# A change to a kernel

A Trainium2 kernel in Tile. Each change is traced through the code before it is run; then its result is given, and at the end why.

## The inputs

The reference program's inputs, by name, type and shape:

~~~text
L0_attn_x: float32 [8, 256, 128]
L0_attn_in_w: float32 [256, 128]
L0_attn_in_b: float32 [256]
L0_attn_conv_w: float32 [256, 1, 4]
L0_attn_conv_b: float32 [256]
L0_attn_xp_w: float32 [32, 256]
L0_attn_xp_b: float32 [32]
L0_attn_out_w: float32 [128, 16]
L0_attn_out_b: float32 [128]
L0_ffn_w1_w: float32 [512, 128]
L0_ffn_w1_s: float32 [512]
L0_ffn_w2_w: float32 [512, 128]
L0_ffn_w2_s: float32 [512]
L0_ffn_h1_w: float32 [512, 512]
L0_ffn_h1_s: float32 [512]
L0_ffn_h2_w: float32 [512, 512]
L0_ffn_h2_s: float32 [512]
L0_ffn_w3_w: float32 [128, 512]
L0_ffn_w3_s: float32 [128]
L1_attn_wq: float32 [128, 1024]
L1_attn_wk: float32 [128, 1024]
L1_attn_wv: float32 [128, 1024]
L1_attn_wo: float32 [1024, 128]
L1_attn_W1: float32 [16, 64, 64]
L1_attn_b1: float32 [16, 1, 64]
L1_attn_theta: float32 [16, 64, 1]
L1_attn_theta_bias: float32 [16, 1, 1]
L1_attn_alpha: float32 [64]
L1_attn_gamma: float32 [16, 1, 64]
L1_attn_beta: float32 [16, 1, 64]
L1_ffn_gate_w: float32 [8, 128]
L1_ffn_gate_b: float32 [8]
L1_ffn_w1: float32 [8, 128, 512]
L1_ffn_b1: float32 [8, 512]
L1_ffn_w2: float32 [8, 512, 128]
L1_ffn_b2: float32 [8, 128]
L1_ffn_sw1: float32 [128, 512]
L1_ffn_sb1: float32 [512]
L1_ffn_sw2: float32 [512, 128]
L1_ffn_sb2: float32 [128]
~~~

## The kernel

This version passes the check below. Parts that the changes do not touch are left out, as marked.

~~~python
from contextlib import ExitStack
import numpy as np
import concourse.bacc as bacc
import concourse.bass as bass
import concourse.tile as tile
from concourse import mybir
from concourse._compat import with_exitstack
from concourse.bass_utils import run_bass_kernel_spmd
from concourse.masks import make_identity
F32 = mybir.dt.float32
AF = mybir.ActivationFunctionType
ALU = mybir.AluOpType
AX = mybir.AxisListType
P = 128
B, S, D = 8, 256, 128
NS = 16
DI = 256
FF = 512
NX = 3 * NS
H, HD, K = 16, 64, 64
HH = H // 2
NCH = S // K
NBP = B // 2
HC = H * HD
E = 8
NE = E + 1
TB = NBP * P
NT = NCH * NBP
NJ = 2 * B * S // P + E - 1
GJ = 3
NG = NJ // GJ
CAP = B * S + P
NXG = E * CAP + (NJ - 2 * B * S // P) * P
ROW = D + 2
SLOTS = (5, 2, 1, 4, 0, 3)
EARLY, ROUTE = 6, 5
AT_SILU, AT_SILU_1, AT_XP = 7, 10, 11
FFN = ((0, 2), (1, 11), (2, 16), (3, 3), (4, 4))
SHARED = ((4, 3), (5, 4), (14, 4), (15, 2), (16, 3))
ROUTED = ((6, 5), (7, 4), (8, 6), (9, 5), (10, 4), (11, 6), (12, 5), (13, 3), (14, 2))
RESULTS = ((15, 2), (16, 4), (17, 2))
C_EW2, C_EB1, C_EB2 = FF, 2 * FF, 2 * FF + 4
NEW = C_EB2 + D
I32 = mybir.dt.int32
C_INB, C_CW, C_CB = 0, 2, 10
C_W1S, C_W2S, C_H1S, C_H2S = 12, 16, 20, 24
C_ALPHA, C_INVK, C_XPB = 28, 29, 30
NCOL = C_XPB + 1
R_B1, R_BE = 0, HC
R_G, R_TH = 0, HC
@with_exitstack
def tile_two_layers(ctx: ExitStack, tc: tile.TileContext, t: dict, out: bass.AP):
    nc = tc.nc
    const = ctx.enter_context(tc.tile_pool(name="const", bufs=1))
    small = ctx.enter_context(tc.tile_pool(name="small", bufs=2))
    ps1 = ctx.enter_context(tc.tile_pool(name="ps1", bufs=4, space=bass.MemoryType.PSUM))
    ps2 = ctx.enter_context(tc.tile_pool(name="ps2", bufs=2, space=bass.MemoryType.PSUM))
    side = {}
    side_ctx = ExitStack()
    side["ffn"] = side_ctx.enter_context(tc.tile_pool(name="ffn", bufs=1, side="right"))
    def bank(name):
        return ps1.tile([P, 512], F32, tag="bank", name=name)
    def two_banks(name):
        return ps2.tile([P, 2, 512], F32, tag="two", name=name)
    def resident(name, shape):
        return const.tile(shape, F32, tag=name, name=name)
    def resident_i(name, shape):
        return const.tile(shape, I32, tag=name, name=name)
    def load(name, shape, pool=const):
        sb = pool.tile(shape, F32, tag=name, name=name)
        nc.sync.dma_start(out=sb, in_=t[name])
        return sb
# ... lines 73 to 104 left out
    x1 = [resident(f"x1_{n}", [P, NBP, D]) for n in range(NCH)]
# ... lines 106 to 110 left out
    def transfer(**what):
        ins = nc.gpsimd.indirect_dma_start(**what).ins
        tc.add_manual_dep(
            ins, turn[0].name,
            mybir.DependencyInfo(mybir.DependencyClass.NoSync, mybir.DependencyReason.DATA),
            reason="in turn",
        )
        return ins
    def rsqrt(dst, src, scale, eps, width):
        v = small.tile([P, H], F32, tag="rs_v", name="rs_v")
        nc.gpsimd.tensor_scalar(v[:, :width], src, scale, eps, ALU.mult, ALU.add)
        turn[:] = [nc.gpsimd.tensor_tensor(dst, v[:, :width], neg_half[:, :width], ALU.pow).ins]
    pending = []
    def later(f):
        pending.append(f)
    def flush():
        now, pending[:] = pending[:], []
        for f in now:
            f()
    def flush_all():
        while pending:
            flush()
    def ln_stats(src):
        st = small.tile([P, NBP, 6], F32, tag="ln_st", name="ln_st")
        mv = small.tile([P, NBP, 2], F32, tag="ln_mv", name="ln_mv")
        for i in range(NBP):
            nc.vector.bn_stats(st[:, i, :], src[:, i, :])
        for i in range(NBP):
            nc.vector.bn_aggr(mv[:, i, :], st[:, i, :])
        rstd = small.tile([P, NBP], F32, tag="ln_r", name="ln_r")
        rsqrt(rstd, mv[:, :, 1], 1.0, 1e-5, NBP)
        return mv, rstd
    def ln_apply_T(src, stats, xn, dstT):
        mv, rstd = stats
        pt = bank("ln_pt").rearrange("p (i q) -> p i q", i=NBP)
        for i in range(NBP):
            nc.vector.tensor_scalar(
                xn[:, i, :], src[:, i, :], mv[:, i, 0:1], rstd[:, i : i + 1], ALU.subtract, ALU.mult
            )
            nc.tensor.transpose(pt[:, i, :], xn[:, i, :], ident)
        nc.scalar.copy(dstT, pt)
# ... lines 152 to 157 left out
    def empty_rows(pool):
        rows = pool.tile([P, ROW], F32, tag="empty", name="empty", bufs=1)
        nc.gpsimd.memset(rows, 0.0)
        nc.gpsimd.memset(rows[:, D : D + 1], float(2 * B * S))
        nc.gpsimd.memset(rows[:, D + 1 : ROW], -1.0)
        return rows
    slot = resident_i("slot", [P, NT, 2])
    second = resident("second", [P, NT])
    nc.gpsimd.iota(
        second.bitcast(I32), [[P, NT]], base=B * S, channel_multiplier=1
# ... lines 168 to 174 left out
    ready = []
    def scatter(tt, k, rows):
        ins = transfer(
            out=xg_dram,
            out_offset=bass.IndirectOffsetOnAxis(ap=slot[:, tt, k : k + 1], axis=0),
            in_=rows,
            in_offset=None,
        )
        tc.declare_no_dep(ins, group="scatter", reason="distinct rows")
        tc.add_to_no_dep_group("scatter", ins)
    def ffn_steps(n):
        s = {}
        def first(m):
            if m == 0:
                s["g"] = ffn.tile([P, 4, TB], F32, tag="g", name="g", bufs=2)
# ... lines 190 to 194 left out
            gs = ffn.tile([P, TB], F32, tag="gs", name="gs", bufs=2)
# ... lines 196 to 201 left out
        def hidden(w, c, src, dst, m):
            if m == 0:
                s[dst] = ffn.tile([P, 4, TB], F32, tag="g", name=dst, bufs=2)
            pm = bank("pm")
            for k in range(4):
                nc.tensor.matmul(
                    pm, lhsT=w[:, k, m * P : (m + 1) * P], rhs=s[src][:, k, :],
                    start=(k == 0), stop=(k == 3),
                )
            nc.scalar.activation(s[dst][:, m, :], pm, AF.Gelu, scale=cols[:, c + m : c + m + 1])
        def mix(half):
            if half == 0:
                s["po"] = bank("po0")
            for bp in (2 * half, 2 * half + 1):
                for k in range(4):
                    nc.tensor.matmul(
                        s["po"][:, bp * D : (bp + 1) * D], lhsT=s["g2"][:, k, bp * P : (bp + 1) * P],
                        rhs=w3[:, k, :], start=(bp == 0 and k == 0), stop=False,
                    )
        def join():
            nc.tensor.matmul(
                s["po"], lhsT=ysp[:, n].rearrange("p x k -> p (x k)"),
                rhs=out_w.rearrange("p b d -> p (b d)"), start=False, stop=True,
            )
            later(residual)
        def last():
            mix(1)
            join()
        def residual():
            nc.vector.tensor_tensor(
                x1[n], x1[n], s["po"].rearrange("p (b d) -> p b d", b=NBP), ALU.add
            )
            s["stats"] = ln_stats(x1[n])
            later(norm)
        def norm():
            s["row"] = const.tile([P, NBP, ROW], F32, tag="xn1", name="xn1")
            s["xn"] = s["row"][:, :, 0:D]
            ln_apply_T(x1[n], s["stats"], s["xn"], xnT[n])
            nc.gpsimd.tensor_copy(s["row"][:, :, D], second[:, mine])
            nc.gpsimd.tensor_tensor(x1[n], x1[n], kc[:, None, :].to_broadcast([P, NBP, D]), ALU.add)
            later(gates)
        def gates():
            s["pg"] = bank("pg")[:, : NBP * (E + H)].rearrange("p (b c) -> p b c", b=NBP)
            for bp in range(NBP):
                nc.tensor.matmul(s["pg"][:, bp, :], lhsT=xnT[n][:, bp, :], rhs=gw, start=True, stop=True)
            later(scores)
        def scores():
            sg = small.tile([P, NBP, E + H], F32, tag="sg", name="sg")
            nc.vector.tensor_tensor(
                sg, s["pg"], gb[:, None, :].to_broadcast([P, NBP, E + H]), ALU.add
            )
            nc.scalar.activation(sg, sg, AF.Sigmoid)
            later(lambda: rates(sg))
        def rates(sg):
            nc.vector.tensor_scalar(eta[:, n], sg[:, :, E : E + H], te, None, ALU.mult)
            s["s"] = sg[:, :, 0:E]
            work = const.tile([P, 7, NBP * E], F32, tag="rt", name="rt")
            s["w"] = [work[:, i, :] for i in range(7)]
            choose(0)
            later(lambda: choose(1))
        def t_e(ap):
            return ap.rearrange("p (t e) -> p t e", e=E)
        def e_t(ap):
            return ap.rearrange("p (e t) -> p e t", e=E)
        mine = slice(n * NBP, (n + 1) * NBP)
        def choose(k):
# ... lines 268 to 274 left out
            mr = small.tile([P, NBP], F32, tag="tk_mr", name="tk_mr") if k else s["row"][:, :, D + 1]
# ... lines 276 to 286 left out
        def find_slots():
# ... lines 288 to 297 left out
            slot_f = small.tile([P, NBP, 2], F32, tag="slot_f", name="slot_f")
# ... lines 299 to 313 left out
    with (
        tc.tile_pool(name="l0", bufs=1) as l0, tc.tile_pool(name="l0b", bufs=2) as l0b,
        tc.manual_schedule(engines=by_hand),
    ):
        out_b = l0.tile([P, D], F32, tag="out_b", name="out_b")
# ... lines 319 to 323 left out
        xp_w = l0.tile([P, 2, 64], F32, tag="xp_w", name="xp_w")
# ... lines 325 to 327 left out
        w3s = l0.tile([P, D], F32, tag="w3s", name="w3s")
        nc.sync.dma_start(out=w3s, in_=t["w3s"].partition_broadcast(P))
        out_w = ffn.tile([P, NBP, D], F32, tag="out_w", name="out_w")
# ... lines 331 to 333 left out
        wk = load("wk", [P, HC])
        rows_g = l0.tile([P, 2 * HC], F32, tag="rows_g", name="rows_g")
# ... lines 336 to 340 left out
        wo = load("wo", [P, HH, D])
# ... lines 342 to 347 left out
        hp = [l0b.tile([P, B, S + 3], F32, tag="hp", name="hp") for half in range(2)]
        for half in range(2):
            nc.gpsimd.memset(hp[half][:, :, 0:3], 0.0)
        ysp = ffn.tile([P, NCH, 2, K], F32, tag="ysp", name="ysp")
        nc.gpsimd.memset(ysp, 0.0)
        def layernorm0(n, stats):
            xn = l0b.tile([P, NBP, D], F32, tag="ln_xn", name="ln_xn")
            ln_apply_T(x1[n], stats, xn, xnT[n])
            nc.gpsimd.tensor_tensor(
                x1[n], x1[n], out_b[:, None, :].to_broadcast([P, NBP, D]), ALU.add
            )
        hs = []
        def project_in(half):
            for n in range(NCH):
                ph = bank("ph")
                nc.tensor.matmul(
                    ph, lhsT=in_w[:, half * P : (half + 1) * P], rhs=xnT[n], start=True, stop=True
                )
                nc.scalar.activation(
                    hp[half][:, :, 3 + n * K : 3 + (n + 1) * K],
                    ph.rearrange("p (b k) -> p b k", b=B),
                    AF.Identity,
                    bias=cols[:, C_INB + half : C_INB + half + 1],
                )
        def convolve(half):
            hc = l0.tile([P, B, S], F32, tag=f"hc_{half}", name=f"hc_{half}")
# ... lines 374 to 404 left out
        def behind_convolution(ins):
            tc.add_manual_dep(
                ins.ins, convolved.name,
                mybir.DependencyInfo(mybir.DependencyClass.Sync, mybir.DependencyReason.DATA),
                reason="memory",
            )
        for step in steps[4:AT_SILU]:
# ... lines 412 to 418 left out
        xpT = l0b.tile([P, B, S + 3], F32, tag="hp", name="xpT")
# ... lines 420 to 435 left out
        ab = l0.tile([P, 3, S], F32, tag="ab", name="ab")
        nc.sync.dma_start(
            out=ab, in_=xp_dram.rearrange("x b (s w) t -> (x b s) w t", w=3)
        )
        behind = NXG - E * CAP
        nc.sync.dma_start(
            out=xg_dram[E * CAP :, :].rearrange("(j p) d -> p j d", p=P),
            in_=empty[:, None, :].to_broadcast([P, behind // P, ROW]),
        )
        for step in steps[AT_XP:12]:
# ... lines 446 to 449 left out
        th = rows_g[:, R_TH : R_TH + HC]
        nc.vector.tensor_tensor(th, th, wk, ALU.mult)
        nc.vector.tensor_reduce(
            gw[:, E : E + H], th.rearrange("p (h d) -> p h d", h=H), AX.X, ALU.add
# ... lines 454 to 460 left out
        gam2 = resident("gam2", [P, H, HD])
        behind_convolution(nc.gpsimd.tensor_tensor(wv, wv, wk, ALU.subtract))
        nc.gpsimd.tensor_tensor(wv, wv, rows_g[:, R_G : R_G + HC], ALU.mult)
        behind_convolution(nc.gpsimd.tensor_tensor(gam2, gam, gam, ALU.mult))
        behind_convolution(nc.gpsimd.tensor_tensor(beta, beta, gam, ALU.mult))
        bpad = l0.tile([P, HH, P], F32, tag="bpad", name="bpad")
        behind_convolution(nc.gpsimd.tensor_copy(bpad, headT[:, 1, :].unsqueeze(2).to_broadcast([P, HH, P])))
        B0 = rows_b[:, R_B1 : R_B1 + HC].rearrange("p (h d) -> p h d", h=H)
        def centre(src, groups):
            m = small.tile([P, H], F32, tag="cmean", name="cmean")[:, :groups]
            nc.vector.tensor_reduce(m, src, AX.X, ALU.add)
            nc.vector.tensor_scalar(m, m, 1.0 / HD, None, ALU.mult)
            nc.vector.tensor_tensor(
                src, src, m.unsqueeze(2).to_broadcast([P, groups, HD]), ALU.subtract
            )
        centre(W0, HH)
        centre(B0, H)
        nc.scalar.activation(ab[:, 1], ab[:, 1], AF.Silu)
        nc.scalar.activation(ab[:, 0], ab[:, 0], AF.Exp)
        nc.scalar.activation(ab[:, 0], ab[:, 0], AF.Exp, scale=-1.0)
        nc.vector.tensor_tensor(ab[:, 1], ab[:, 1], ab[:, 2], ALU.mult)
        ys = l0.tile([P, S], F32, tag="ys", name="ys")
        nc.vector.tensor_tensor_scan(ys, ab[:, 0], ab[:, 1], 0.0, ALU.mult, ALU.add)
        for par in range(2):
            q = slice(par * 64, par * 64 + 64)
            nc.vector.tensor_copy(ysp[q, :, par, :], ys[q, :].rearrange("p (n k) -> p n k", n=NCH))
        for step in steps[12:14]:
            step()
        ffn1 = ffn_steps(1)
        pf = bank("pf")
        for hp_ in range(HH):
            nc.tensor.matmul(
                pf[:, 0:D], lhsT=wqT[:, hp_, :], rhs=wo[:, hp_, :], start=(hp_ == 0), stop=(hp_ == HH - 1)
            )
        wqo = resident("wqo", [P, D])
        nc.scalar.copy(wqo, pf[:, 0:D])
        pf2 = bank("pf2")[:, 0:D]
        for hp_ in range(HH):
            nc.tensor.matmul(
                pf2, lhsT=bpad[:, hp_, :], rhs=wo[:, hp_, :], start=(hp_ == 0), stop=(hp_ == HH - 1)
            )
        steps[14]()
        nc.vector.scalar_tensor_tensor(kc, shared_w[:, C_EB2:NEW], 0.1, pf2, ALU.mult, ALU.add)
        flush()
        ffn1[0]()
        nc.vector.tensor_tensor(
            wo, wo, headT[:, 0, :].unsqueeze(2).to_broadcast([P, HH, D]), ALU.mult
        )
        ffn1[1]()
        flush()
        for step in ffn1[2:EARLY]:
            step()
            flush()
        flush_all()
    l1 = ctx.enter_context(tc.tile_pool(name="l1", bufs=1, reuse_waits="tile"))
    l1b = ctx.enter_context(tc.tile_pool(name="l1b", bufs=2, reuse_waits="tile"))
    def open_moe():
        side_ctx.close()
        side["moe"] = ctx.enter_context(tc.tile_pool(name="moe", bufs=2, side="right", reuse_waits="tile"))
# ... lines 520 to 523 left out
    def routing_steps():
        r = {}
        def work(name):
            return side["moe"].tile([P, NEW], F32, tag="ew", name=name, bufs=4)
        def constants():
# ... lines 529 to 536 left out
            r["tiles"] = w[:, 100 : 100 + E]
            r["last"] = w[:, 110 : 110 + E]
            r["row"] = w[:, 120 : 120 + NJ]
            r["first"] = w[:, 160 : 160 + NJ]
            r["past"] = w[:, 200 : 200 + NJ * E].rearrange("p (j e) -> p j e", e=E)
            r["full"] = w[:, 520 : 520 + E * NT].rearrange("p (e t) -> p e t", e=E)
        def tiles():
            n_tiles, last, past = r["tiles"], r["last"], r["past"]
            nc.vector.tensor_copy(taken, free)
            for e in range(E):
                reg = nc.sync.value_load(taken[0:1, e : e + 1], min_val=0, max_val=NXG - P)
                ins = nc.sync.dma_start(out=xg_dram[bass.ds(reg, P), :], in_=r["empty"]).ins
                tc.declare_no_dep(ins, group="scatter", reason="distinct rows")
                tc.add_to_no_dep_group("scatter", ins)
            nc.vector.tensor_tensor(last, free, room, ALU.subtract)
            nc.vector.tensor_tensor(
                r["full"], last.unsqueeze(2).to_broadcast([P, E, NT]),
                r["count128"][:, None, :].to_broadcast([P, E, NT]), ALU.is_gt,
            )
            nc.vector.tensor_reduce(n_tiles, r["full"], AX.X, ALU.add)
            nc.vector.tensor_tensor_scan(last, all_ones[:, 0:E], n_tiles, 0.0, ALU.mult, ALU.add)
            nc.vector.tensor_tensor(
                past, last[:, None, :].to_broadcast([P, NJ, E]),
                r["count"][:, :, None].to_broadcast([P, NJ, E]), ALU.is_le,
            )
# ... lines 562 to 565 left out
        def rows():
            past, first, row = r["past"], r["first"], r["row"]
            nc.vector.tensor_tensor(
                past, past, r["tiles"][:, None, :].to_broadcast([P, NJ, E]), ALU.mult
            )
            nc.vector.tensor_reduce(first, past, AX.X, ALU.add)
            nc.vector.tensor_tensor(first, r["count"], first, ALU.subtract)
            nc.vector.tensor_scalar(first, first, float(P), None, ALU.mult)
            nc.vector.scalar_tensor_tensor(first, row, float(CAP // P), first, ALU.mult, ALU.add)
            nc.vector.tensor_copy(xrow, first)
        def results():
            nc.vector.tensor_scalar(
                tile_rank, r["row"], -1.0 / P, float(E), ALU.mult, ALU.add
            )
            load_first_tiles()
        def weights():
            tot = small.tile([P, NT], F32, tag="tk_tot", name="tk_tot")
            nc.vector.tensor_tensor(tot, wgt[:, :, 0], wgt[:, :, 1], ALU.add)
            nc.vector.tensor_scalar(tot, tot, 1e-6, None, ALU.add)
            nc.vector.reciprocal(tot, tot)
            nc.vector.tensor_tensor(wgt, wgt, tot.unsqueeze(2).to_broadcast([P, NT, 2]), ALU.mult)
        return [constants, tiles, rows, results, weights]
    def shared_steps(n, half):
        held = {}
        pairs = slice(2 * half, 2 * half + 2)
        def first():
            held["hid"] = side["moe"].tile([P, 4, 2 * P], F32, tag="hid", name="hid", bufs=1)
            for i in range(2):
# ... lines 594 to 600 left out
                for j in range(2):
                    m = 2 * i + j
                    nc.scalar.activation(
                        held["hid"][:, m, :], pm[:, j, :], AF.Gelu,
                        bias=shared_w[:, C_EB1 + m : C_EB1 + m + 1],
                    )
        def second():
            py = bank("py")[:, : 2 * D]
            for i in range(2):
                for m in range(4):
                    nc.tensor.matmul(
                        py[:, i * D : (i + 1) * D], lhsT=held["hid"][:, m, i * P : (i + 1) * P],
                        rhs=shared_w[:, C_EW2 + m * D : C_EW2 + (m + 1) * D],
                        start=(m == 0), stop=(m == 3),
                    )
            x = x1[n][:, pairs, :]
            later(
                lambda: nc.vector.scalar_tensor_tensor(
                    x, py.rearrange("p (b d) -> p b d", b=2), 0.1, x, ALU.mult, ALU.add
                )
            )
        return [first, second]
    ew, xg, xgT, hidden, ysum, unsummed, ats = {}, {}, {}, {}, {}, [], {}
    def expert_weights(j):
        if j < NJ:
            w = side["moe"].tile([P, NEW], F32, tag="ew", name=f"ew_{j}", bufs=4)
            r = nc.sync.value_load(wrow[0:1, j : j + 1], min_val=0, max_val=E * P)
            nc.sync.dma_start(out=w, in_=t["moe_w"][bass.ds(r, P), :])
            ew[j] = w
    def routed_tokens(g):
        if g < NG:
            xg[g] = side["moe"].tile([P, GJ, ROW], F32, tag="xg", name="xg", bufs=3)
            for i in range(GJ):
                j = g * GJ + i
                r = nc.sync.value_load(xrow[0:1, j : j + 1], min_val=0, max_val=NXG - P)
                nc.sync.dma_start(out=xg[g][:, i, :], in_=xg_dram[bass.ds(r, P), :])
    def routed_tokens_T(g):
        if g < NG:
            pt = bank("pxg")[:, : GJ * P].rearrange("p (j q) -> p j q", j=GJ)
            src = xg.pop(g)
            for j in range(GJ):
                nc.tensor.transpose(pt[:, j, :], src[:, j, 0:D], ident)
            ats[g] = side["moe"].tile([P, GJ], I32, tag="ats", name="ats", bufs=3)
            def places():
                first = small.tile([P, GJ], F32, tag="first", name="first")
                nc.vector.tensor_tensor(
                    first, src[:, :, D + 1], tile_rank[:, g * GJ : (g + 1) * GJ], ALU.is_equal
                )
                nc.vector.scalar_tensor_tensor(
                    ats[g], first, -float(B * S), src[:, :, D], ALU.mult, ALU.add
                )
            later(places)
            xgT[g] = side["moe"].tile([P, GJ, P], F32, tag="xgT", name="xgT")
            nc.scalar.copy(xgT[g], pt)
    def routed_first(j):
        w = ew[j]
        ph = bank("phd")
        hid = side["moe"].tile([P, 4, P], F32, tag="rhid", name="rhid")
# ... lines 659 to 669 left out
    def routed_second(j):
        w = ew[j]
        hid = hidden.pop(j)
        py = bank("pyr")[:, :D]
        for m in range(4):
            nc.tensor.matmul(
                py, lhsT=hid[:, m, :], rhs=w[:, C_EW2 + m * D : C_EW2 + (m + 1) * D],
                start=(m == 0), stop=(m == 3),
            )
        unsummed.append((j, py))
    def routed_sums():
        for j, py in unsummed:
            g, i = divmod(j, GJ)
            if i == 0:
                ysum[g] = side["moe"].tile([P, GJ, D], F32, tag="ys", name="ys", bufs=3)
            nc.vector.tensor_tensor(ysum[g][:, i, :], py, ew.pop(j)[:, C_EB2:NEW], ALU.add)
            ready.append(lambda g=g, i=i: scatter_results(g, i))
        unsummed.clear()
    def scatter_results(g, i):
        ins = transfer(
            out=y_dram, out_offset=bass.IndirectOffsetOnAxis(ap=ats[g][:, i : i + 1], axis=0),
            in_=ysum[g][:, i, :], in_offset=None, bounds_check=2 * B * S - 1, oob_is_err=False,
        )
        tc.declare_no_dep(ins, group="results", reason="distinct rows")
        tc.add_to_no_dep_group("results", ins)
    def load_first_tiles():
        routed_tokens(0)
        for j in range(3):
            expert_weights(j)
        routed_tokens(1)
# ... lines 700 to 707 left out
        if j % GJ == 1:
            routed_tokens_T(j // GJ + 1)
        if j + 1 < NJ:
            routed_first(j + 1)
        if j < NJ:
            routed_second(j)
    def result_steps(n, k):
        held = {}
        def fetch():
            if n < NCH - 1:
                y = side["moe"].tile([P, NEW], F32, tag="ew", name="yc", bufs=4)[:, 0 : NBP * D]
            else:
                y = side["moe"].tile([P, NBP * D], F32, tag="rhid", name="yc")
            held["y"] = y.rearrange("p (b d) -> p b d", b=NBP)
            row = k * B * S + n * TB
            nc.sync.dma_start(
                out=held["y"], in_=y_dram[row : row + TB, :].rearrange("(b p) d -> p b d", p=P)
            )
        def weigh():
            for bp in range(NBP):
                nc.scalar.activation(
                    held["y"][:, bp, :], held["y"][:, bp, :], AF.Copy,
                    scale=wgt[:, n * NBP + bp, k : k + 1],
                )
        def add():
            nc.vector.tensor_tensor(x1[n], x1[n], held["y"], ALU.add)
        return fetch, weigh, add
    Wst = [l1.tile([P, 2, HH, HD], F32, tag=f"W_{bp}", name=f"W_{bp}") for bp in range(NBP)]
    Bst = [l1.tile([P, H, HD], F32, tag=f"B_{bp}", name=f"B_{bp}") for bp in range(NBP)]
    def heads(ap):
        return ap.rearrange("p (h d) -> p h d", h=H)
    ALL = slice(0, H)
    HALVES = (slice(0, HH), slice(HH, H))
    def pairs_of(heads):
        return slice(heads.start // 2, heads.stop // 2)
    def full(ap):
        return ap.rearrange("p a b -> p (a b)")
    def project(xT, w, name):
        pp = two_banks(name)
        for j in range(2):
            nc.tensor.matmul(pp[:, j, :], lhsT=xT, rhs=w[:, j * 512 : (j + 1) * 512], start=True, stop=True)
        return heads(full(pp))
    def transpose_pairs(src, name, bufs=2, heads=ALL, held=None):
        if held is None:
            held = [
                two_banks(f"p{name}").rearrange("p b (h q) -> p b h q", h=HH),
                l1b.tile([P, HH, P], F32, tag=name, name=name, bufs=bufs),
            ]
        pt, dst = held
        part = pairs_of(heads)
        for hp in range(part.start, part.stop):
            for b in range(2):
                rb = slice(b * 64, b * 64 + 64)
                nc.tensor.transpose(
                    pt[:, b, hp, :], src[rb, 2 * hp : 2 * hp + 2, :].rearrange("p a c -> p (a c)"),
                    ident[rb, rb],
                )
        nc.scalar.copy(dst.rearrange("p h (b q) -> p b h q", b=2)[:, :, part], pt[:, :, part])
        return held
    queries = {}
    def query_pairs(c, h0):
        if c not in queries:
            queries[c] = l1b.tile([P, HH, 2 * P], F32, tag="xqT", name="xqT")
        n, half = divmod(c, 2)
        pq = full(two_banks("pq")).rearrange("p (h q) -> p h q", q=2 * P)
        for i in range(HH // 2):
            nc.tensor.matmul(
                pq[:, i, :], lhsT=wq[:, (h0 + i) * P : (h0 + i + 1) * P],
                rhs=xnT[n][:, 2 * half : 2 * half + 2, :], start=True, stop=True,
            )
        nc.scalar.copy(queries[c][:, h0 : h0 + HH // 2, :], pq)
    def apply_W(xT, t0, W, name, stop=True):
        pz = two_banks(name)
        z4 = pz.rearrange("p a (h d) -> p a h d", h=HH)
        opened = []
        for hp in range(HH):
            for b in range(2):
                for a in range(2):
                    ra, rb = slice(a * 64, a * 64 + 64), slice(b * 64, b * 64 + 64)
                    ins = nc.tensor.matmul(
                        z4[rb, a, hp, :], lhsT=xT[ra, hp, t0 + b * 64 : t0 + b * 64 + 64],
                        rhs=W[ra, hp, :] if W is W0 else W[ra, b, hp, :],
                        start=stop or hp == 0, stop=stop,
                    ).ins
                    if hp == HH - 1:
                        opened.append(ins)
        return z4, opened
    def add_bias(dst, z4, bias):
        by_pair = "p (h a) d -> p h a d"
        nc.vector.tensor_tensor(
            dst.rearrange(by_pair, a=2), z4.rearrange("p a h d -> p h a d"),
            bias.rearrange(by_pair, a=2), ALU.add,
        )
    def per_head(ap):
        return ap.unsqueeze(2).to_broadcast([P, ap.shape[1], HD])
    def square(z, heads=ALL, sq=None):
        if sq is None:
            sq = l1b.tile([P, H, HD], F32, tag="scr", name="sq")
        nc.scalar.activation(sq[:, heads], z[:, heads], AF.Square)
        return sq
    def variance(sq, heads=ALL, v=None):
        if v is None:
            v = small.tile([P, H], F32, tag="var", name="var")
        nc.vector.tensor_reduce(v[:, heads], sq[:, heads], AX.X, ALU.add)
        return v
    def inverse_std(sq):
        v = variance(sq)
        r = small.tile([P, H], F32, tag="rstd", name="rstd")
        rsqrt(r, v, 1.0 / HD, 1e-6, H)
        return r
    class Unit:
        def __init__(self, u):
            self.u = u
            self.n, self.bp = divmod(u, NBP)
            self.opened = []
        def old(self):
            return (W0, B0) if self.n == 0 else (Wst[self.bp], Bst[self.bp])
        def keys(self):
            self.xk = l1b.tile([P, H, HD], F32, tag="xk", name="xk", bufs=3)
            nc.scalar.copy(self.xk, project(xnT[self.n][:, self.bp, :], wk, "pk"))
        def keys_T(self):
            _, self.xkT = transpose_pairs(self.xk, "xkT", bufs=1)
        def queries(self, early):
            if early == (self.n == NCH - 1):
                query_pairs(self.u // 2, HH // 2 * (self.u % 2))
        def project_target(self):
            self.pv = project(xnT[self.n][:, self.bp, :], wv, "pv")
        def target(self):
            self.t = l1b.tile([P, H, HD], F32, tag="u", name="u", bufs=1)
            nc.vector.tensor_tensor(self.t, beta, self.pv, ALU.subtract)
        def apply_keys(self):
            self.z4, _ = apply_W(self.xkT, 0, self.old()[0], "pz")
        def states(self):
            self.xh = l1b.tile([P, H, HD], F32, tag="xh", name="xh")
            add_bias(self.xh, self.z4, self.old()[1])
            self.sq = square(self.xh)
        def states_std(self):
            self.r = inverse_std(self.sq)
        def normalise(self, parts=(ALL,)):
            self.er = small.tile([P, H], F32, tag="er", name="er")
            self.g = l1b.tile([P, H, HD], F32, tag="gx", name="gx")
            self.s12 = small.tile([P, 2, H], F32, tag="s12", name="s12")
            for k in parts:
                xh, g = self.xh[:, k], self.g[:, k]
                nc.vector.tensor_tensor(xh, xh, per_head(self.r[:, k]), ALU.mult)
                if k is parts[0]:
                    nc.vector.tensor_tensor(self.er, self.r, eta[:, self.n, self.bp, :], ALU.mult)
                nc.gpsimd.tensor_tensor(g, xh, gam2[:, k], ALU.mult)
                turn[:] = [nc.gpsimd.tensor_tensor(g, g, self.t[:, k], ALU.add).ins]
        def means(self, k=ALL):
            xh, g, s12 = self.xh[:, k], self.g[:, k], self.s12[:, :, k]
            nc.vector.tensor_reduce(s12[:, 0], g, AX.X, ALU.add)
            scr = l1b.tile([P, H, HD], F32, tag="scr", name="scr")[:, k]
            nc.vector.tensor_tensor(scr, g, xh, ALU.mult)
            nc.vector.tensor_reduce(s12[:, 1], scr, AX.X, ALU.add)
            nc.vector.tensor_tensor(s12, s12, per_hd[:, :, k], ALU.mult)
        def gradient(self, k=ALL):
            xh, g = self.xh[:, k], self.g[:, k]
            nc.vector.tensor_tensor(xh, xh, per_head(self.s12[:, 1, k]), ALU.mult)
            nc.vector.tensor_tensor(g, g, xh, ALU.subtract)
            nc.vector.tensor_tensor(g, g, per_head(self.s12[:, 0, k]), ALU.subtract)
            ins = nc.vector.tensor_tensor(g, g, per_head(self.er[:, k]), ALU.mult).ins
            for before in self.opened:
                tc.add_manual_dep(
                    ins, before.name,
                    mybir.DependencyInfo(mybir.DependencyClass.Sync, mybir.DependencyReason.DATA),
                    reason="one bank",
                )
        def cross(self):
            if self.n < NCH - 1:
                return
            pa = two_banks("pa")
            a4 = pa.rearrange("p a (h q) -> p a h q", h=HH)
            q, t0 = queries[self.u // 2], self.u % 2 * P
            for hp in range(HH):
                for b in range(2):
                    for a in range(2):
                        ra, rb = slice(a * 64, a * 64 + 64), slice(b * 64, b * 64 + 64)
                        nc.tensor.matmul(
                            a4[rb, a, hp, :], lhsT=self.xkT[ra, hp, b * 64 : b * 64 + 64],
                            rhs=q[ra, hp, t0 + b * 64 : t0 + b * 64 + 64], start=True, stop=True,
                        )
            if self.u % 2:
                at = side["moe"].tile([P, HC], F32, tag="at", name="at", bufs=1)
            else:
                at = rows_b[:, R_B1 : R_B1 + HC]
            nc.scalar.activation(at, full(pa), AF.Identity, bias=minus_one, scale=-1.0)
            self.at = at.rearrange("p (a h q) -> p a h q", a=2, h=HH)
        def open_queries(self):
            if self.n == NCH - 1:
                self.z4, self.opened = apply_W(
                    queries[self.u // 2], self.u % 2 * P, Wst[self.bp], "pzq", stop=False
                )
        def steps_of_W(self, k=ALL):
            if self.n == NCH - 1:
                part = pairs_of(k)
                for hp in range(part.start, part.stop):
                    for a in range(2):
                        for b in range(2):
                            rb = slice(b * 64, b * 64 + 64)
                            nc.tensor.matmul(
                                self.z4[rb, a, hp, :], lhsT=self.at[rb, a, hp, :],
                                rhs=self.g[rb, 2 * hp + a, :], start=False, stop=(hp == HH - 1),
                            )
                return
            g = self.g
            self.pw = two_banks("pw")
            w4 = self.pw.rearrange("p b (h d) -> p b h d", h=HH)
            for hp in range(HH):
                for a in range(2):
                    for b in range(2):
                        ra, rb = slice(a * 64, a * 64 + 64), slice(b * 64, b * 64 + 64)
                        nc.tensor.matmul(
                            w4[ra, b, hp, :], lhsT=self.xk[rb, 2 * hp + a, :], rhs=g[rb, 2 * hp + a, :],
                            start=True, stop=True,
                        )
            self.w4 = w4
            self.pb = two_banks("pb")
            for j in range(2):
                nc.tensor.matmul(
                    self.pb[:, j, :], lhsT=block_ones, rhs=full(g[:, j * HH : (j + 1) * HH, :]),
                    start=True, stop=True,
                )
        def update(self):
            if self.n == NCH - 1:
                return
            W, b = self.old()
            if self.n == 0:
                W = W0[:, None].to_broadcast([P, 2, HH, HD])
            nc.vector.tensor_tensor(Wst[self.bp], W, self.w4, ALU.subtract)
            nc.vector.tensor_tensor(Bst[self.bp], b, heads(full(self.pb)), ALU.subtract)
        def apply_queries(self):
            if self.n < NCH - 1:
                self.z4, _ = apply_W(queries[self.u // 2], self.u % 2 * P, Wst[self.bp], "pzq")
        def outputs(self, parts=(ALL,)):
            if parts is HALVES:
                self.o = l1b.tile([P, H, HD], F32, tag="xk", name="o", bufs=3)
            else:
                self.o = l1b.tile([P, H, HD], F32, tag="o", name="o", bufs=1)
            self.sq = None
            for k in parts:
                add_bias(self.o[:, k], self.z4[:, :, pairs_of(k)], Bst[self.bp][:, k])
                self.sq = square(self.o, k, self.sq)
        def outputs_std(self):
            self.r = inverse_std(self.sq)
        def last_tables(self):
            root = small.tile([P, 1], F32, tag="root", name="root", bufs=1)
            nc.scalar.activation(root, self.g[:, H - 1, 0:1], AF.Sqrt, bias=root_eps, scale=0.0)
        def last_std(self):
            v = None
            for k in HALVES:
                v = variance(self.sq, k, v)
            self.r = small.tile([P, H], F32, tag="rstd", name="rstd")
            nc.scalar.activation(self.r, v, AF.Sqrt, scale=1.0 / HD, bias=root_eps)
            nc.vector.reciprocal(self.r, self.r)
        def normalise_outputs(self, k=ALL):
            nc.vector.tensor_tensor(self.o[:, k], self.o[:, k], per_head(self.r[:, k]), ALU.mult)
        def outputs_T(self, k=ALL):
            self.oT = transpose_pairs(self.o, "oT", bufs=1, heads=k, held=getattr(self, "oT", None))
        def open_mix(self):
            self.po = bank("po1")[:, :D]
            nc.tensor.matmul(
                self.po, lhsT=xnT[self.n][:, self.bp, :], rhs=wqo, start=True, stop=False
            )
        def mix_heads(self, k=ALL):
            part = pairs_of(k)
            for hp in range(part.start, part.stop):
                nc.tensor.matmul(
                    self.po, lhsT=self.oT[1][:, hp, :], rhs=wo[:, hp, :], start=False,
                    stop=(hp == HH - 1),
                )
        def residual(self):
            x = x1[self.n][:, self.bp, :]
            nc.vector.tensor_tensor(x, x, self.po, ALU.add)
    units = NCH * NBP
    fill = {u: [] for u in range(units + 2)}
    gets = dict(RESULTS)
    steps = ffn1[EARLY:] + ffn_steps(2) + ffn_steps(3)
    for turn_u, k in FFN:
        fill[turn_u] += [steps.pop(0) for _ in range(k)]
    fill[ROUTE - 1] += [open_moe]
    route = routing_steps()
    shared = [step for n in range(NCH) for half in range(2) for step in shared_steps(n, half)]
    for turn_u, k in SHARED:
        fill[turn_u] += [shared.pop(0) for _ in range(k)]
    fill[ROUTE] += route
    routed = [lambda j=j: routed_step(j) for j in range(NJ + 1)]
    for turn_u, k in ROUTED:
        fill[turn_u] += [routed.pop(0) for _ in range(k)]
    results = [result_steps(n, k) for n in range(NCH) for k in range(2)]
    fetched = []
    ctx.enter_context(tc.manual_schedule(engines={mybir.EngineType.DVE}))
    live = {0: Unit(0)}
    live[0].keys()
    live[0].keys_T()
    live[0].queries(early=False)
    live[0].apply_keys()
    for u in range(units - 1):
        new = Unit(u + 1) if u + 1 < units else None
        if new:
            live[u + 1] = new
        z, g, o = live.get(u), live.get(u - 1), live.pop(u - 2, None)
        todo = fill[u]
        def transfers(k):
            for _ in range(min(k, len(ready))):
                ready.pop(0)()
        slots = [0] * len(SLOTS)
        for k in range(len(todo)):
            slots[SLOTS[k % len(SLOTS)]] += 1
        def filler():
            flush()
            for _ in range(slots.pop(0)):
                flush()
                todo.pop(0)()
        while fetched:
            fetched.pop(0)()
        if z:
            z.states()
# ... lines 1026 to 1028 left out
        if g:
            g.means()
        filler()
        if new:
            new.keys_T()
        if z:
            z.states_std()
        transfers(3)
        if z:
            z.project_target()
            z.target()
        if o:
            o.normalise_outputs()
        filler()
        if new:
            new.queries(early=False)
        if o:
            o.outputs_T()
        if g:
            g.open_queries()
            g.gradient()
        filler()
        if o:
            o.open_mix()
            o.mix_heads()
        if z:
            z.normalise()
        transfers(3)
        if g:
            g.steps_of_W()
        if o:
            o.residual()
        filler()
        if g:
# ... lines 1063 to 1069 left out
        if g:
            g.outputs()
        filler()
        if g:
            g.outputs_std()
        transfers(2)
        for _ in range(gets.get(u, 0)):
            fetch, weigh, add = results.pop(0)
            fetch()
            weigh()
            fetched.append(add)
    o, g, z = live[units - 3], live[units - 2], live[units - 1]
    first, second = HALVES
    weighed, added = [], []
    def last_filler(u, k):
        for _ in range(min(k, len(fill[u]))):
            fill[u].pop(0)()
    def get(k):
        for _ in range(min(k, len(results))):
            fetch, weigh, add = results.pop(0)
            fetch()
            weighed.append(weigh)
            added.append(add)
    def weigh(k):
        for _ in range(min(k, len(weighed))):
            weighed.pop(0)()
    def put(k):
        for _ in range(min(k, len(added))):
            added.pop(0)()
    results = [results[k] for k in (0, 1, 2, 3, 6, 7, 4, 5)]
    flush_all()
    ctx.enter_context(
        tc.manual_schedule(
            engines={mybir.EngineType.DVE, mybir.EngineType.PE, mybir.EngineType.Activation}
        )
    )
    u = units - 1
    z.states()
    z.cross()
    g.open_queries()
    g.means()
    last_filler(u, 1)
    z.states_std()
    transfers(3)
    z.project_target()
    g.gradient()
    last_filler(u, 1)
    z.target()
    flush()
    o.normalise_outputs()
    g.steps_of_W()
    o.outputs_T()
    z.normalise(HALVES)
    transfers(len(ready))
    get(6)
    g.outputs()
    flush()
    z.open_queries()
    o.open_mix()
    o.mix_heads()
    last_filler(u, len(fill[u]))
    u += 1
    z.means(first)
    g.outputs_std()
    z.gradient(first)
    last_filler(u, 1)
    z.steps_of_W(first)
    o.residual()
    flush()
    z.means(second)
    z.gradient(second)
    last_filler(u, 1)
    weigh(2)
    put(1)
    z.steps_of_W(second)
    g.normalise_outputs()
    g.outputs_T()
    z.outputs(HALVES)
    z.last_tables()
    put(1)
    flush()
    get(2)
    z.last_std()
    g.open_mix()
    g.mix_heads()
    weigh(2)
    put(1)
    last_filler(u, len(fill[u]))
    z.open_mix()
    z.normalise_outputs(first)
    weigh(2)
    z.outputs_T(first)
    z.normalise_outputs(second)
    z.outputs_T(second)
    put(1)
    g.residual()
    weigh(2)
    flush_all()
    put(4)
    z.mix_heads(first)
    z.mix_heads(second)
    for n in range(NCH - 1):
        nc.sync.dma_start(out=out[n], in_=x1[n])
    nc.sync.dma_start(out=out[NCH - 1][:, 0 : NBP - 1, :], in_=x1[NCH - 1][:, 0 : NBP - 1, :])
    z.residual()
    nc.sync.dma_start(out=out[NCH - 1][:, NBP - 1, :], in_=x1[NCH - 1][:, NBP - 1, :])
def _f(a):
    return np.ascontiguousarray(np.asarray(a))
def _by_tile(x):
    return _f(x.reshape(NBP, 2, NCH, K, D).transpose(2, 1, 3, 0, 4).reshape(NCH, P, NBP, D))
def _chunks(v):
    return v.reshape(-1, P).T
def _layouts(i):
    i = {k: np.asarray(v) for k, v in i.items()}
# ... lines 1184 to 1195 left out
    cols = np.concatenate(
        [
            _chunks(i[a + "in_b"]), conv_w, _chunks(i[a + "conv_b"]),
            _chunks(i[f + "w1_s"]), _chunks(i[f + "w2_s"]), _chunks(i[f + "h1_s"]), _chunks(i[f + "h2_s"]),
            np.tile(i[q + "alpha"], 2)[:, None], np.tile(inv_k, 2)[:, None], xp_b[:, None],
# ... lines 1201 to 1206 left out
    def k_major(w):
        return w.reshape(-1, P, w.shape[-1]).transpose(1, 0, 2)
# ... lines 1209 to 1219 left out
    laid = {
# ... lines 1221 to 1235 left out
        "wq": i[q + "wq"],
        "wk": i[q + "wk"],
        "wv": i[q + "wv"],
        "wo": i[q + "wo"].reshape(HH, P, D).transpose(1, 0, 2),
        "wqT": k_major(i[q + "wq"].T),
        "headT": np.stack([i[q + k].reshape(HH, P).T for k in ("gamma", "beta")], axis=1),
# ... lines 1242 to 1246 left out
def kernel(**inputs):
    arrays = _layouts(inputs)
    nc = bacc.Bacc("TRN2", target_bir_lowering=False, num_devices=1)
    t = {
        k: nc.dram_tensor(f"in_{k}", v.shape, mybir.dt.from_np(v.dtype), kind="ExternalInput").ap()
        for k, v in arrays.items()
    }
    out = nc.dram_tensor("out", (NCH, P, NBP, D), F32, kind="ExternalOutput").ap()
# ... lines 1255 to 1257 left out
    y = r.results[0]["out"]
    return _f(y.reshape(NCH, 2, K, NBP, D).transpose(3, 1, 0, 2, 4).reshape(B, S, D))
~~~

## The check

Each version is built for the chip and then run in the instruction-level simulator with its race detector on. The run must end, and the outputs must be finite and agree with the reference within bounds. A version can fail by a data race, a semaphore race, a deadlock, NaN or inf, wrong values, a read of memory that it has not written, or a refusal by the build. The simulator fills memory that was never written with NaN and refuses most reads of bytes that still belong to an earlier tile. Tile gives a tile its slot at its first write; tiles of one tag take their slots in the order in which the code first writes them, while other ready work may be reordered; a deadlock over slots is found when the kernel is built.

## Change 1, to the kernel above

~~~diff
--- before.py
+++ after.py
@@ -714,7 +714,9 @@
     def result_steps(n, k):
         held = {}
         def fetch():
-            if n < NCH - 1:
+            if n == NCH - 2:
+                y = wk[:, k * NBP * D : (k + 1) * NBP * D]
+            elif n < NCH - 1:
                 y = side["moe"].tile([P, NEW], F32, tag="ew", name="yc", bufs=4)[:, 0 : NBP * D]
             else:
                 y = side["moe"].tile([P, NBP * D], F32, tag="rhid", name="yc")
@@ -729,8 +731,15 @@
                     held["y"][:, bp, :], held["y"][:, bp, :], AF.Copy,
                     scale=wgt[:, n * NBP + bp, k : k + 1],
                 )
-        def add():
-            nc.vector.tensor_tensor(x1[n], x1[n], held["y"], ALU.add)
+        def add(behind=None):
+            if behind is None:
+                nc.vector.tensor_tensor(x1[n], x1[n], held["y"], ALU.add)
+            else:
+                tc.add_manual_dep(
+                    nc.gpsimd.tensor_tensor(x1[n], x1[n], held["y"], ALU.add).ins, behind.name,
+                    mybir.DependencyInfo(mybir.DependencyClass.Sync, mybir.DependencyReason.DATA),
+                    reason="memory",
+                )
         return fetch, weigh, add
     Wst = [l1.tile([P, 2, HH, HD], F32, tag=f"W_{bp}", name=f"W_{bp}") for bp in range(NBP)]
     Bst = [l1.tile([P, H, HD], F32, tag=f"B_{bp}", name=f"B_{bp}") for bp in range(NBP)]
@@ -747,13 +756,10 @@
         for j in range(2):
             nc.tensor.matmul(pp[:, j, :], lhsT=xT, rhs=w[:, j * 512 : (j + 1) * 512], start=True, stop=True)
         return heads(full(pp))
-    def transpose_pairs(src, name, bufs=2, heads=ALL, held=None):
-        if held is None:
-            held = [
-                two_banks(f"p{name}").rearrange("p b (h q) -> p b h q", h=HH),
-                l1b.tile([P, HH, P], F32, tag=name, name=name, bufs=bufs),
-            ]
-        pt, dst = held
+    def transpose_pairs(src, name, bufs=2, heads=ALL, dst=None):
+        pt = two_banks(f"p{name}").rearrange("p b (h q) -> p b h q", h=HH)
+        if dst is None:
+            dst = l1b.tile([P, HH, P], F32, tag=name, name=name, bufs=bufs)
         part = pairs_of(heads)
         for hp in range(part.start, part.stop):
             for b in range(2):
@@ -763,7 +769,7 @@
                     ident[rb, rb],
                 )
         nc.scalar.copy(dst.rearrange("p h (b q) -> p b h q", b=2)[:, :, part], pt[:, :, part])
-        return held
+        return dst
     queries = {}
     def query_pairs(c, h0):
         if c not in queries:
@@ -826,7 +832,7 @@
             self.xk = l1b.tile([P, H, HD], F32, tag="xk", name="xk", bufs=3)
             nc.scalar.copy(self.xk, project(xnT[self.n][:, self.bp, :], wk, "pk"))
         def keys_T(self):
-            _, self.xkT = transpose_pairs(self.xk, "xkT", bufs=1)
+            self.xkT = transpose_pairs(self.xk, "xkT", bufs=1)
         def queries(self, early):
             if early == (self.n == NCH - 1):
                 query_pairs(self.u // 2, HH // 2 * (self.u % 2))
@@ -843,7 +849,7 @@
             self.sq = square(self.xh)
         def states_std(self):
             self.r = inverse_std(self.sq)
-        def normalise(self, parts=(ALL,)):
+        def normalise(self, parts=(ALL,), between=None):
             self.er = small.tile([P, H], F32, tag="er", name="er")
             self.g = l1b.tile([P, H, HD], F32, tag="gx", name="gx")
             self.s12 = small.tile([P, 2, H], F32, tag="s12", name="s12")
@@ -851,6 +857,8 @@
                 xh, g = self.xh[:, k], self.g[:, k]
                 nc.vector.tensor_tensor(xh, xh, per_head(self.r[:, k]), ALU.mult)
                 if k is parts[0]:
+                    if between:
+                        between()
                     nc.vector.tensor_tensor(self.er, self.r, eta[:, self.n, self.bp, :], ALU.mult)
                 nc.gpsimd.tensor_tensor(g, xh, gam2[:, k], ALU.mult)
                 turn[:] = [nc.gpsimd.tensor_tensor(g, g, self.t[:, k], ALU.add).ins]
@@ -867,6 +875,7 @@
             nc.vector.tensor_tensor(g, g, xh, ALU.subtract)
             nc.vector.tensor_tensor(g, g, per_head(self.s12[:, 0, k]), ALU.subtract)
             ins = nc.vector.tensor_tensor(g, g, per_head(self.er[:, k]), ALU.mult).ins
+            self.last = ins
             for before in self.opened:
                 tc.add_manual_dep(
                     ins, before.name,
@@ -940,7 +949,7 @@
             if self.n < NCH - 1:
                 self.z4, _ = apply_W(queries[self.u // 2], self.u % 2 * P, Wst[self.bp], "pzq")
         def outputs(self, parts=(ALL,)):
-            if parts is HALVES:
+            if self.u >= NCH * NBP - 2:
                 self.o = l1b.tile([P, H, HD], F32, tag="xk", name="o", bufs=3)
             else:
                 self.o = l1b.tile([P, H, HD], F32, tag="o", name="o", bufs=1)
@@ -962,8 +971,11 @@
             nc.vector.reciprocal(self.r, self.r)
         def normalise_outputs(self, k=ALL):
             nc.vector.tensor_tensor(self.o[:, k], self.o[:, k], per_head(self.r[:, k]), ALU.mult)
+        def scale_outputs(self):
+            for h in range(H):
+                nc.scalar.activation(self.o[:, h], self.o[:, h], AF.Copy, scale=self.r[:, h : h + 1])
         def outputs_T(self, k=ALL):
-            self.oT = transpose_pairs(self.o, "oT", bufs=1, heads=k, held=getattr(self, "oT", None))
+            self.oT = transpose_pairs(self.o, "oT", bufs=1, heads=k, dst=getattr(self, "oT", None))
         def open_mix(self):
             self.po = bank("po1")[:, :D]
             nc.tensor.matmul(
@@ -973,7 +985,7 @@
             part = pairs_of(k)
             for hp in range(part.start, part.stop):
                 nc.tensor.matmul(
-                    self.po, lhsT=self.oT[1][:, hp, :], rhs=wo[:, hp, :], start=False,
+                    self.po, lhsT=self.oT[:, hp, :], rhs=wo[:, hp, :], start=False,
                     stop=(hp == HH - 1),
                 )
         def residual(self):
@@ -1093,9 +1105,9 @@
     def weigh(k):
         for _ in range(min(k, len(weighed))):
             weighed.pop(0)()
-    def put(k):
+    def put(k, behind=None):
         for _ in range(min(k, len(added))):
-            added.pop(0)()
+            added.pop(0)(behind)
     results = [results[k] for k in (0, 1, 2, 3, 6, 7, 4, 5)]
     flush_all()
     ctx.enter_context(
@@ -1114,64 +1126,59 @@
     z.project_target()
     g.gradient()
     last_filler(u, 1)
-    z.target()
+    o.scale_outputs()
+    z.normalise(HALVES, z.target)
+    g.steps_of_W()
+    transfers(len(ready))
+    get(8)
+    weigh(1)
+    o.outputs_T()
     flush()
-    o.normalise_outputs()
-    g.steps_of_W()
-    o.outputs_T()
-    z.normalise(HALVES)
-    transfers(len(ready))
-    get(6)
     g.outputs()
-    flush()
     z.open_queries()
+    weigh(1)
     o.open_mix()
     o.mix_heads()
     last_filler(u, len(fill[u]))
     u += 1
     z.means(first)
     g.outputs_std()
+    weigh(4)
     z.gradient(first)
-    last_filler(u, 1)
+    last_filler(u, 2)
     z.steps_of_W(first)
+    g.scale_outputs()
+    z.means(second)
+    z.gradient(second)
+    z.last_tables()
+    g.outputs_T()
+    z.steps_of_W(second)
+    g.open_mix()
+    g.mix_heads()
     o.residual()
     flush()
-    z.means(second)
-    z.gradient(second)
-    last_filler(u, 1)
-    weigh(2)
-    put(1)
-    z.steps_of_W(second)
-    g.normalise_outputs()
-    g.outputs_T()
+    put(3, z.last)
     z.outputs(HALVES)
-    z.last_tables()
-    put(1)
-    flush()
-    get(2)
     z.last_std()
-    g.open_mix()
-    g.mix_heads()
-    weigh(2)
-    put(1)
+    weigh(1)
     last_filler(u, len(fill[u]))
-    z.open_mix()
     z.normalise_outputs(first)
-    weigh(2)
     z.outputs_T(first)
     z.normalise_outputs(second)
     z.outputs_T(second)
     put(1)
     g.residual()
-    weigh(2)
     flush_all()
-    put(4)
+    weigh(1)
+    put(2)
+    z.open_mix()
     z.mix_heads(first)
     z.mix_heads(second)
+    put(2)
+    z.residual()
     for n in range(NCH - 1):
         nc.sync.dma_start(out=out[n], in_=x1[n])
     nc.sync.dma_start(out=out[NCH - 1][:, 0 : NBP - 1, :], in_=x1[NCH - 1][:, 0 : NBP - 1, :])
-    z.residual()
     nc.sync.dma_start(out=out[NCH - 1][:, NBP - 1, :], in_=x1[NCH - 1][:, NBP - 1, :])
 def _f(a):
     return np.ascontiguousarray(np.asarray(a))
~~~

### Trace

1. The diff, hunk by hunk.
 - `fetch`: results of chunk n=2 land in `wk[:, k*512:(k+1)*512]` instead of an `ew` tile.
 - `add(behind=None)`: gains a GpSimd form with a Sync dependency.
 - `transpose_pairs`: takes a new `two_banks` tile per call and returns only `dst`; `keys_T`, `outputs_T` and `mix_heads` are adapted.
 - `normalise`: takes `between`, run after the first half of `xh`.
 - `gradient`: stores `self.last`.
 - `outputs`: tag `xk` for units 14 and 15.
 - `scale_outputs`: 16 ScalarE Copies in place, scaled by `r[:, h:h+1]`.
 - `put`: passes `behind`.
 - Tail: reordered under program order for DVE, PE and Activation.

2. Does `wk` still have readers when the results land? `wk` is a const tile [128, 1024]; the slices are 0:512 and 512:1024, each `NBP * D = 512` wide, so they are disjoint and in bounds. Its printed readers are `th`, the `wv` subtraction and `keys()`. The last unit built is 15, at u=14 of `range(units - 1)`; its `keys()` call sits in unprinted lines. The tail's `z.project_target()` reads `wv`, and no tail call reads `wk`. The DMA write follows the last matmul as a tracked write after read on one named tile.

3. Fetch order and slots. `RESULTS` names turns 15 to 17, and the loop ends at 14, so all eight results remain. The reordered list is (0,0),(0,1),(1,0),(1,1),(3,0),(3,1),(2,0),(2,1). `get(8)` takes four `ew` tiles (bufs=4), two `rhid` tiles (bufs=2) and the two halves of `wk`. `ROUTED` sums to 40 = NJ+1, so every routed step was issued by turn 14 and `flush_all()` precedes the tail. `routed_step` is partly left out, but the visible ends of the expert tiles (`routed_sums`, `routed_second`) come earlier. No result tile needs a slot held by another result tile.

4. Can a fetch read `y_dram` before its scatters? `transfers(len(ready))` stands directly before `get(8)`. The flush formerly ahead of it now comes later; could it have filled `ready`? `fill[15]` holds shared steps 11 and 12 only, and step 11 queues only an `x1[2]` add. `ready` is therefore complete already.

5. Weigh and put counts. Weighs: 1, 1, 4, 1, 1 = 8. Puts: 3, 1, 2, 2 = 8. At `put(3, z.last)` six are weighed; at `put(1)` seven; at `put(2)` eight, reaching index 5; the last `put(2)` reaches index 7. Every add follows its own weigh, and each result is added once.

6. The GpSimd adds: operands `x1[0]`, `x1[1]` and `ew` tiles are all SBUF, so the engine may access them; the Trainium skill bars GpSimd only from PSUM. The two adds on `x1[0]` follow one another on Pool. Could one core read another's unfinished rows? The skill states that core k serves partitions 16k to 16k+15 of every instruction, and both adds are elementwise on the same partitions, so no core reads another's rows. `z.last` is the final DVE multiply of `z.gradient(second)`, traced before the put, and the argument order (dependent, earlier name) matches `behind_convolution`. The later DVE add of (1,1) takes a tracked dependency on Pool's `x1[1]` write.

7. `two` slots (2), in tail order.
 - `z.states` frees pz15.
 - `z.cross` takes pa15, freed by the ACT write of `at`.
 - pzq14 opens and stays.
 - pv15 takes the other slot. It is now read inside `z.normalise` by `z.target`, still before poT13 is written.
 - poT13 is freed by its ACT copy; pzq14 by `g.outputs()`.
 - pzq15 opens; poT14 takes the other slot and is copied before `z.steps_of_W(second)`.
 - `z.outputs(HALVES)` frees pzq15; the two halves of poT15 then take one tile each.
 At most two are live, and each release precedes the next need in program order.

8. `bank` slots (4). Step 11's py is held across step 12's pm and freed by `flush()` before po1_13. Then po1_13, step 13's py, step 14's pm and po1_14 coexist; the printed Gelus of step 14 precede `g.open_mix()`. Even if step 14 takes two pm tiles, both are read by then. `o.residual()` and `flush()` free two; step 15's py and po1_15 come later, and `flush_all()` and `g.residual()` precede the latter. No cycle. Step 14's `hid` (bufs=1) follows step 13's matmuls.

9. SBUF rotations. `xk` (3): for n=3, `xk` is read only by `keys_T`, because `steps_of_W` returns early; o_14 and o_15 fit. `oT` (1): oT13 is read by `o.mix_heads()` before the copy from poT14; oT14 by `g.mix_heads()` before z's. `rstd` (2): outputs_13's is consumed by `o.scale_outputs()` and states_15's by `z.normalise` before outputs_14's is written; outputs_14's is read by `g.scale_outputs()` before `last_std`. `scr` (2): sq_14 and the first means scratch fill both, and `g.outputs_std()` frees sq_14 before the second means. `u` (1): t_14 was last read in turn 14. The changes close within the counts.

10. Split transposes. For z, the first call has no `oT`, so `dst` is made; the second receives it. Each call writes heads `part` of its own `pt` and copies only that `part`; together they write all eight pairs before `z.mix_heads`. No unwritten PSUM column is read.

11. PSUM row tiles. `open_queries` writes bank a from row tile a, `steps_of_W` from row tile b. The skill says two TensorE writes from different row tiles of one tiling mode into one bank × quadrant collide when nothing orders them. `gradient` still makes its last multiply wait for `opened`, and `steps_of_W` reads that g. For unit 14 the order is open, gradient, steps; for unit 15 open, `gradient(first)`, steps. The ordering stands.

12. In-order waits: ACT's first weigh now precedes the poT13 copy. It waits for fetch and scatters. Nothing there needs the later ACT copy, so this is delay only.

13. Other moved reads. `between()` writes `self.t` before the first Pool add that reads it. `last_tables` reads `g[:, 15, 0:1]` after `gradient(second)`, hence written. `scale_outputs` multiplies each head's 64 columns by its own r, equal to `normalise_outputs`; the ACT scale form is the one `weigh` has. The output DMAs follow every add, `z.residual()` included.

14. Weighing: no fault was found in the printed lines. The riskiest new access is the DMA into `wk`, closed by the absence of any tail call to `keys()` together with tracking on that one tile. Next is the stretch of PSUM slot order, closed by the counts in steps 7 and 8. The remaining doubt lies in unprinted lines of `routed_step` and of the loop. The forecast is a pass.

Verdict before the run: it passes the check (chance of passing: 86 in 100).

### Result

The version passed the check. It also gave the right result on a Trainium2 chip.

## Why change 1 passed

A near version deadlocked:

~~~text
DeadlockException: Deadlock detected!
Tile yc_6638 (needed by I-6639, InstDMACopy from kernel.py::723) is waiting for a slot of tag 'ew' of pool 'moe' (bufs=4); all of that tag's slots are held by yc_6394, yc_6396, yc_6398, yc_6400.
Tile o_6407 (needed by I-6408, InstTensorTensor from kernel.py::794) is waiting for a slot of tag 'o' (without tag= or offset=, a tile's tag is its name) of pool 'l1b' (bufs=1); all of that tag's slots are held by o_6221.
If the tiles on a line above must be live at the same time, raise bufs= for their tag or give some of them another tag.
  line 1252, in kernel: with tile.TileContext(nc) as tc:
~~~

From that version to this one (the hunks that bear on the fault; 3 others are left out):

~~~diff
--- before.py
+++ after.py
@@ -715,5 +715,7 @@
         held = {}
         def fetch():
-            if n < NCH - 1:
+            if n == NCH - 2:
+                y = wk[:, k * NBP * D : (k + 1) * NBP * D]
+            elif n < NCH - 1:
                 y = side["moe"].tile([P, NEW], F32, tag="ew", name="yc", bufs=4)[:, 0 : NBP * D]
             else:
@@ -940,5 +950,5 @@
                 self.z4, _ = apply_W(queries[self.u // 2], self.u % 2 * P, Wst[self.bp], "pzq")
         def outputs(self, parts=(ALL,)):
-            if parts is HALVES:
+            if self.u >= NCH * NBP - 2:
                 self.o = l1b.tile([P, H, HD], F32, tag="xk", name="o", bufs=3)
             else:
@@ -962,4 +972,7 @@
         def normalise_outputs(self, k=ALL):
             nc.vector.tensor_tensor(self.o[:, k], self.o[:, k], per_head(self.r[:, k]), ALU.mult)
+        def scale_outputs(self):
+            for h in range(H):
+                nc.scalar.activation(self.o[:, h], self.o[:, h], AF.Copy, scale=self.r[:, h : h + 1])
         def outputs_T(self, k=ALL):
             self.oT = transpose_pairs(self.o, "oT", bufs=1, heads=k, dst=getattr(self, "oT", None))
@@ -1114,60 +1127,57 @@
     g.gradient()
     last_filler(u, 1)
+    o.scale_outputs()
     z.normalise(HALVES, z.target)
     g.steps_of_W()
     transfers(len(ready))
-    get(6)
+    get(8)
+    weigh(1)
+    o.outputs_T()
     flush()
     g.outputs()
     z.open_queries()
-    o.normalise_outputs()
-    o.outputs_T()
+    weigh(1)
+    o.open_mix()
+    o.mix_heads()
     last_filler(u, len(fill[u]))
     u += 1
     z.means(first)
     g.outputs_std()
+    weigh(4)
     z.gradient(first)
-    o.open_mix()
-    o.mix_heads()
-    last_filler(u, 1)
+    last_filler(u, 2)
     z.steps_of_W(first)
-    weigh(2)
+    g.scale_outputs()
     z.means(second)
     z.gradient(second)
-    last_filler(u, 1)
     z.last_tables()
+    g.outputs_T()
     z.steps_of_W(second)
+    g.open_mix()
+    g.mix_heads()
     o.residual()
     flush()
+    put(3, z.last)
     z.outputs(HALVES)
-    put(1)
     z.last_std()
-    g.normalise_outputs()
-    g.outputs_T()
-    g.open_mix()
+    weigh(1)
+    last_filler(u, len(fill[u]))
     z.normalise_outputs(first)
     z.outputs_T(first)
     z.normalise_outputs(second)
     z.outputs_T(second)
-    g.mix_heads()
-    last_filler(u, len(fill[u]))
     put(1)
-    get(2)
-    weigh(2)
+    g.residual()
+    flush_all()
+    weigh(1)
     put(2)
-    flush()
-    weigh(2)
     z.open_mix()
     z.mix_heads(first)
     z.mix_heads(second)
-    g.residual()
-    flush_all()
     put(2)
-    weigh(2)
-    put(2)
+    z.residual()
     for n in range(NCH - 1):
         nc.sync.dma_start(out=out[n], in_=x1[n])
     nc.sync.dma_start(out=out[NCH - 1][:, 0 : NBP - 1, :], in_=x1[NCH - 1][:, 0 : NBP - 1, :])
-    z.residual()
     nc.sync.dma_start(out=out[NCH - 1][:, NBP - 1, :], in_=x1[NCH - 1][:, NBP - 1, :])
 def _f(a):
~~~

The easiest place to break was the slot for unit 14's `o`. In the near version `g.outputs()` stood ahead of `o.normalise_outputs()` and `o.outputs_T()`, and both outputs used tag `o` with `bufs=1`. The add that first writes `o_6407` (I-6408) waits for `o_6221`. That tile, likely unit 13's, is freed only after its transposes, which need a normalise standing behind that add on the vector engine, whose order is manual. This closes a cycle.

The `yc_6638` line is likely downstream. The `ew` slots are freed by adds from `put`, which stand behind the blocked add. The passing version fetches chunk 2 into `wk` and so asks for no fifth `ew` tile.

Two edits break the cycle. `if self.u >= NCH * NBP - 2:` moves unit 14's output to tag `xk`, which has three slots. Also, `o.scale_outputs()` on the scalar engine and `o.outputs_T()` now precede `g.outputs()`. Either alone appears enough (not run). In the kernel before change 1, `o.normalise_outputs()` and `o.outputs_T()` preceded `g.outputs()`, which protected the single slot.

The rule comes from the code and the message: a one-slot tile's last reader must not depend on work queued behind the next tile's first write.

The trace in hindsight. The forecast was right. Step 9 decided it: "o_14 and o_15 fit" in `xk`, since units 12 to 15 return early from `steps_of_W`, leaving `xk` with `keys_T` as its only printed reader there. It did not name the danger that the near version met, the single `o` slot, nor that `o.outputs_T()` stays ahead of `g.outputs()`, as it did before the change. Recounts agree: `ROUTED` sums to 40, weighs and puts are 8 each, four `ew` and two `rhid` tiles are taken. Steps 2, 3 and 8 lean on left-out lines (the call to `keys()`, `routed_step`, `shared_steps`). The pass, in the simulator and on the chip, settles those doubts for this version.

To carry over. When a hand-ordered tail moves a tile's first write ahead of the previous same-tag tile's readers, count that tag's slots and check whether any reader depends on work queued behind that write on the same engine.
